# A change to a kernel

A Trainium2 kernel in raw Bass. Each change is traced through the code before it is run; then its result is given, and at the end why.

## The inputs

The reference program's inputs, by name, type and shape:

~~~text
x: float32 [128, 64, 128]
adj: int32 [128, 64, 64]
L0_gnn_W: float32 [128, 128]
L0_gnn_a: float32 [1, 256]
L0_ffn_Wq_pk: float32 [128, 1024]
L0_ffn_pk_keys: float32 [2, 128, 8, 64]
L0_ffn_Wq: float32 [128, 1024]
L0_ffn_keys_table: float32 [131072, 128]
L0_ffn_values_table: float32 [131072, 128]
L0_ffn_Wo: float32 [1024, 128]
L1_gnn_W_msg: float32 [128, 128]
L1_gnn_W_upd: float32 [128, 128]
L1_gnn_bias: float32 [128]
L1_ffn_attention_mask: float32 [8, 1, 1, 2048]
L1_ffn_wr: float32 [128, 1]
L1_ffn_br: float32 [1]
L1_ffn_w1: float32 [128, 512]
L1_ffn_b1: float32 [512]
L1_ffn_w2: float32 [512, 128]
L1_ffn_b2: float32 [128]
~~~

## The kernel

This version passes the check below. Parts that the changes do not touch are left out, as marked.

~~~python
from contextlib import ExitStack
import numpy as np
import concourse.bass as bass
from concourse import mybir
ALU = mybir.AluOpType
ACT = mybir.ActivationFunctionType
AX = mybir.AxisListType
F32 = mybir.dt.float32
U32 = mybir.dt.uint32
U8 = mybir.dt.uint8
I32 = mybir.dt.int32
P = 128
G = 64
D = 128
H = 8
TOPK = 16
NKEY = 128
DK = 64
HID = 512
HC = HID // P
KEPT = 31
SLOTS = 4
ROW_GROUPS = ((0, 5), (5, 11), (11, TOPK))
NG = len(ROW_GROUPS)
SIDE_HEAD = H - 1
SIDE = 5
SIDE_GROUPS = ((SIDE, 9), (9, 13), (13, TOPK))
ROW_BYTES = 2 * D * 4
SP_FETCHES = ([(j, q, q + 32) for j in (0, 1) for q in range(0, P, 32)]
              + [(4, 0, 32), (4, 32, 64), (4, 64, 96), (4, 96, 112)])
ACT_FETCHES = ([(j, q, q + 16) for j in (2, 3) for q in (0, 16)]
               + [(j, q, q + 12) for j in (2, 3) for q in range(32, P, 12)] + [(4, 112, P)])
SP_ROWS = sum(q1 - q0 for _, q0, q1 in SP_FETCHES)
ACT_ROWS = sum(q1 - q0 for _, q0, q1 in ACT_FETCHES)
assert SP_ROWS + ACT_ROWS == SIDE * P
TURNS = H * NG
HALF = HC // 2
QUAD = 4
EPS = 1e-5
NEG_EDGE = -1.0e9
NEG_CAUSAL = -1.0e30
NEG_TAKEN = -3.0e38
GELU_C = 1.5957691216057308
GELU_A = 0.044715
BLOCKS = ((0, 1, 0, 8), (1, 1, 0, 4), (2, 2, 0, 2), (4, 4, 0, 1),
          (0, 1, 8, 8), (1, 1, 4, 4), (2, 2, 2, 3), (4, 4, 1, 2), (8, 8, 0, 1))
CAND = sum(ni * nj for _, ni, _, nj in BLOCKS)
NEAR = sum(ni * nj for _, ni, _, nj in BLOCKS[:4])
PLACE = 2.0 ** 15
class Tile:
    def __init__(self, i, p):
        self.i, self.p, self.n = i, p, i * 2 + p
    def next(self):
        return Tile(self.i, 1) if self.p == 0 else Tile(self.i + 1, 0)
    def prev(self):
        return Tile(self.i, 0) if self.p == 1 else Tile(self.i - 1, 1)
class Steps:
    def __init__(self, eng, sem):
        self.eng, self.sem, self.count = eng, sem, 0
    def mark(self, ins):
        self.count += 1
        ins.then_inc(self.sem, 1)
    def settle(self):
        self.eng.wait_ge(self.sem, self.count)
    def then(self, ins):
        self.mark(ins)
        self.settle()
    def restart(self):
        self.settle()
        self.eng.sem_clear(self.sem)
        self.count = 0
def pool_groups(h):
    return SIDE_GROUPS if h == SIDE_HEAD else ROW_GROUPS
def build(nc, x, adj, gat_wT, gat_a, wq_pk, keysT, wq, table, wo, w_msg, w_upd, bias, wr, br, w1, b1, w2, b2, out):
    TILES = x.shape[0] // P
    ctx = ExitStack()
    with ctx:
        def sb(name, shape, dt=F32):
            return ctx.enter_context(nc.sbuf_tensor(name, shape, dt))
        def bank(name):
            return ctx.enter_context(nc.psum_tensor(name, [P, 4, P], F32))
        def sem(name):
            return ctx.enter_context(nc.semaphore(name))
        def sems(name, n):
            return [sem(f"{name}{i}") for i in range(n)]
        ident = sb("ident", [P, P])
        ident_g = sb("ident_g", [P, G])
        before_g = sb("before_g", [P, G])
        before = sb("before", [P, P])
        causal = sb("causal", [P, P])
        neg_edge = sb("neg_edge", [P, G])
        place_i = sb("place_i", [P, CAND], I32)
        place = sb("place", [P, CAND])
        head_i = sb("head_i", [P, H], I32)
        head_row = sb("head_row", [P, H])
        gat_w_sb = sb("gat_w_sb", [P, D])
        a_cols = sb("a_cols", [P, 2])
        a_left = sb("a_left", [P, P])
        a_right = sb("a_right", [P, P])
        wq_pk_sb = sb("wq_pk_sb", [P, 2 * H * DK])
        keys_sb = sb("keys_sb", [P, H, 2, NKEY])
        wq_sb = sb("wq_sb", [P, H * D])
        wo_sb = sb("wo_sb", [P, H, D])
        w_msg_sb = sb("w_msg_sb", [P, D])
        w_upd_sb = sb("w_upd_sb", [P, D])
        bias_sb = sb("bias_sb", [P, D])
        wr_col = sb("wr_col", [P, 1])
        wr_sb = sb("wr_sb", [P, P])
        br_sb = sb("br_sb", [P, 1])
        w1_sb = sb("w1_sb", [P, HID])
        b1_sb = sb("b1_sb", [P, HC])
        w2_sb = sb("w2_sb", [P, HC, D])
        b2_sb = sb("b2_sb", [P, D])
        x_in = sb("x_in", [P, 2, D])
        adj_in = sb("adj_in", [P, 2, G], I32)
        adj_f = sb("adj_f", [P, 2, P])
        x1 = sb("x1", [P, 2, D])
        qT = sb("qT", [P, 2, H, P])
        row_idx = sb("row_idx", [P, 2, H, TOPK], U32)
        row_w = sb("row_w", [P, 2, H, TOPK])
        out_sb = sb("out_sb", [P, 2, D])
        ln_stats = sb("ln_stats", [P, 4, 6])
        ln_mv = sb("ln_mv", [P, 4, 2])
        ln_ve = sb("ln_ve", [P, 4])
        ln_log = sb("ln_log", [P, 4])
        ln_r0 = sb("ln_r0", [P, 4])
        ln_c = sb("ln_c", [P, 4])
        ln_r = sb("ln_r", [P, 4])
        xn = sb("xn", [P, 4, D])
        xnT = sb("xnT", [P, 4, P])
        gh_sb = sb("gh_sb", [P, D])
        ghT_sb = sb("ghT_sb", [P, P])
        no_edge = sb("no_edge", [P, G], I32)
        edge_raw = sb("edge_raw", [P, G])
        edge = sb("edge", [P, G])
        gat_negmax = sb("gat_negmax", [P, 1])
        gat_sum = sb("gat_sum", [P, 1])
        gat_rsum = sb("gat_rsum", [P, 1])
        gat_p = sb("gat_p", [P, P])
        gat_pT_sb = sb("gat_pT_sb", [P, P])
        qpT = sb("qpT", [P, H, P])
        best = sb("best", [P, 2 * QUAD, 2, TOPK])
        best_u = sb("best_u", [P, QUAD, 2, TOPK], U32)
        left = sb("left", [P, 4, NKEY])
        pair_left = sb("pair_left", [P, QUAD, CAND])
        top_s = sb("top_s", [P, QUAD, TOPK])
        top_u = sb("top_u", [P, QUAD, TOPK], U32)
        top_place = sb("top_place", [P, QUAD, TOPK])
        apart = sb("apart", [P, QUAD, TOPK // 2, CAND])
        row_f = sb("row_f", [P, QUAD, TOPK])
        top_d = sb("top_d", [P, QUAD, TOPK])
        top_e = sb("top_e", [P, QUAD, TOPK])
        top_sum = sb("top_sum", [P, QUAD])
        top_rsum = sb("top_rsum", [P, QUAD])
        rows = sb("rows", [P, SLOTS, TOPK, 2 * D])
        side = sb("side", [P, 2, SIDE, 2 * D])
        side_f = sb("side_f", [P, SIDE])
        side_at = sb("side_at", [SIDE, 2, P], U32)
        table_bytes = table.bitcast(U8).flatten()
        diag = sb("diag", [P, 2, TOPK, P])
        kT_sb = sb("kT_sb", [P, 2, P])
        kv_sb = sb("kv_sb", [P, 4, 2 * D])
        at_sm = sb("at_sm", [P, 2, P])
        at_negmax = sb("at_negmax", [P, 2])
        at_sum = sb("at_sum", [P, 2])
        at_rsum = sb("at_rsum", [P, 2])
        at_p = sb("at_p", [P, 2, P])
        at_pn = sb("at_pn", [P, 2, P])
        at_pT_sb = sb("at_pT_sb", [P, 2, P])
        at_oT_sb = sb("at_oT_sb", [P, H, P])
        x2 = sb("x2", [P, D])
        x3 = sb("x3", [P, D])
        mh_sb = sb("mh_sb", [P, D + 1])
        deg_c = sb("deg_c", [P, 3])
        upd_b = sb("upd_b", [P, D])
        node_sum = sb("node_sum", [P, D])
        wts = sb("wts", [P, G])
        wts_tmp = sb("wts_tmp", [P, G])
        own_w = sb("own_w", [P, 1])
        rank_gt = sb("rank_gt", [P, 1])
        rank_eq = sb("rank_eq", [P, 1])
        rank = sb("rank", [P, 1])
        scale_w = sb("scale_w", [P, 1])
        hid = sb("hid", [P, HC, P])
        hid_q = sb("hid_q", [P, HC, P])
        hid_a = sb("hid_a", [P, HC, P])
        hid_e = sb("hid_e", [P, HC, P])
        hid_g = sb("hid_g", [P, HC, P])
        y_sb = sb("y_sb", [P, D])
        ps_kv = [bank(f"ps_kv{i}") for i in range(2)]
        ps_sim = [bank(f"ps_sim{i}") for i in range(2)]
        ps_at = bank("ps_at")
        ps_c = bank("ps_c")
        ps_hid = bank("ps_hid")
        ps_pair = ctx.enter_context(nc.psum_tensor("ps_pair", [P, 2 * QUAD, G], F32))
        gat_consts_loaded = sem("gat_consts_loaded")
        consts_loaded = sem("consts_loaded")
        consts_made = sem("consts_made")
        consts_spread = sem("consts_spread")
        x_loaded = sems("x_loaded", 2)
        adj_loaded = sems("adj_loaded", 2)
        inputs_used = sem("inputs_used")
        stored = sems("stored", 2)
        var_ready = sems("var_ready", 4)
        rstd_ready = sems("rstd_ready", 4)
        xn_ready = sems("xn_ready", 4)
        xnT_psum = sems("xnT_psum", 4)
        xnT_ready = sems("xnT_ready", 4)
        gat_h = sem("gat_h")
        gat_h_sb = sem("gat_h_sb")
        gat_e = sem("gat_e")
        gat_e_sb = sem("gat_e_sb")
        gat_max = sem("gat_max")
        gat_exp = sem("gat_exp")
        gat_pT = sem("gat_pT")
        gat_pT_done = sem("gat_pT_done")
        gat_o = sem("gat_o")
        q_psum = sem("q_psum")
        q_copied = sem("q_copied")
        sim_ready = sem("sim_ready")
        sim_used = sem("sim_used")
        top_ready = sem("top_ready")
        top_exp = sem("top_exp")
        choice_ready = sem("choice_ready")
        rows_landed = [sems(f"rows_landed{h}_", NG) for h in range(H)]
        side_cols = sem("side_cols")
        side_psum = sem("side_psum")
        side_ready = sem("side_ready")
        sp_landed = sems("sp_landed", 2)
        act_landed = sems("act_landed", 2)
        side_done = sem("side_done")
        side_go = sem("side_go")
        pool_go = sem("pool_go")
        diag_ready = sem("diag_ready")
        kv_done = sem("kv_done")
        kv_copied = sem("kv_copied")
        at_kT = sem("at_kT")
        at_kT_done = sem("at_kT_done")
        at_s = sem("at_s")
        at_max = sem("at_max")
        at_exp = sem("at_exp")
        at_norm = sem("at_norm")
        at_pT = sem("at_pT")
        at_pT_done = sem("at_pT_done")
        at_oT = sem("at_oT")
        at_oT_done = sem("at_oT_done")
        mem_out = sem("mem_out")
        msg_h = sem("msg_h")
        msg_h_sb = sem("msg_h_sb")
        msg_sum = sem("msg_sum")
        ffn_in = sem("ffn_in")
        hid_ready = sem("hid_ready")
        hid_square = sem("hid_square")
        gelu_arg = sem("gelu_arg")
        gelu_exp = sem("gelu_exp")
        gelu_ready = sem("gelu_ready")
        ffn_out = sem("ffn_out")
        out_ready = sem("out_ready")
        vec_steps = sem("vec_steps")
        vec_go = sem("vec_go")
        act_steps = sem("act_steps")
        GAT_CONSTS = [(a_cols[:, :], gat_a), (gat_w_sb[:, :], gat_wT)]
        CONSTS = [
            (wq_pk_sb[:, :], wq_pk), (keys_sb[0:DK, :, 0, :], keysT[0:DK]), (keys_sb[DK:P, :, 1, :], keysT[DK:P]),
            (wq_sb[:, :], wq), (wo_sb[:, :, :], wo.rearrange("(h d) n -> d h n", d=D)),
            (w_msg_sb[:, :], w_msg), (w_upd_sb[:, :], w_upd), (bias_sb[:, :], bias.partition_broadcast(P)),
            (wr_col[:, :], wr), (br_sb[:, :], br.partition_broadcast(P)), (w1_sb[:, :], w1),
            (b1_sb[:, :], b1), (w2_sb[:, :, :], w2.rearrange("(c p) n -> p c n", p=P)),
            (b2_sb[:, :], b2.partition_broadcast(P)),
        ]
        MEMSETS = 10
        POOL_CONSTS = MEMSETS + 3
        SPREAD = 10
        T_NORM0, T_PROJECT, T_EDGES, T_SOFTMAX, T_MIX, T_NORM1, T_QUERIES = 1, 2, 3, 4, 5, 6, 7
        T_WO, T_NORM2, T_MESSAGES, T_SUMS, T_NORM3, T_HIDDEN, T_OUT = 4, 9, 10, 11, 12, 13, 15
        T_SIMS = (8, 9, 11, 13)
        T_MORE_QUERIES = (20, 21)
        T_KEYS = (8, 10, 12, 14)
        T_PAIRS = (12, 16)
        T_SIDE = 20
        T_FETCHES = tuple(range(21))
        def pair_at(prev, t, turn):
            k = turn // 6 - 1
            return (t, k, turn % 6) if k >= 0 else (prev, H // 2 - 1, turn % 6)
        block = ctx.enter_context(nc.Block())
        def addresses(kind, t, j, q0, q1):
            _, picks = nc.values_load_multi_w_load_instructions(
                side_at[j:j + 1, t.p, q0:q1], engines=(kind,), min_val=0, max_val=(H * NKEY * NKEY - 1) * ROW_BYTES,
                skip_runtime_bounds_check_because="it is made of two keys' numbers and a head's")
            return picks
        def fetch(queue, t, j, q, at):
            return queue.dma_start(side[q:q + 1, t.p, j, :].bitcast(U8), table_bytes[bass.ds(at, ROW_BYTES)].unsqueeze(0))
        @block.sync
        def _(sp):
            def load(t):
                sp.dma_start(x_in[:, t.p, :], x[bass.ds(t.n * P, P), :]).then_inc(x_loaded[t.p], 16)
                sp.dma_start(adj_in[:, t.p, :], adj[bass.ds(t.n * P, P), :]).then_inc(adj_loaded[t.p], 16)
            def side_rows(t):
                sp.wait_ge(side_ready, t.n + 1)
                sp.wait_ge(side_done, t.n + 1)
                sp.sem_inc(side_go, 1)
                for j, q0, q1 in SP_FETCHES:
                    picks = addresses(mybir.EngineType.SP, t, j, q0, q1)
                    for q in range(q0, q1):
                        fetch(sp, t, j, q, picks[q - q0]).then_inc(sp_landed[t.p], 16)
            def load_after(t):
                sp.wait_ge(inputs_used, t.n + 1)
                load(Tile(t.i + 1, t.p))
            def store(t):
                sp.wait_ge(out_ready, t.n + 1)
                sp.dma_start(out[bass.ds(t.n * P, P), :], out_sb[:, t.p, :]).then_inc(stored[t.p], 16)
# ... lines 312 to 374 left out
        def _(dve):
            own = Steps(dve, vec_steps)
            mark, then, settle = own.mark, own.then, own.settle
            V = nc.vector
            def norm_stats(t, j, src):
                then(V.bn_stats(ln_stats[:, j, :], src))
                then(V.bn_aggr(ln_mv[:, j, :], ln_stats[:, j, :]))
                V.tensor_scalar(ln_ve[:, j:j + 1], ln_mv[:, j, 1:2], EPS, None, ALU.add).then_inc(var_ready[j], 1)
            def norm_apply(t, j, src):
                ve, r0, c, r = (b[:, j:j + 1] for b in (ln_ve, ln_r0, ln_c, ln_r))
                dve.wait_ge(rstd_ready[j], t.n + 1)
                then(V.scalar_tensor_tensor(c, r0, r0, ve, ALU.mult, ALU.mult))
                then(V.tensor_scalar(c, c, -0.5, 1.5, ALU.mult, ALU.add))
                then(V.tensor_tensor(r, r0, c, ALU.mult))
                V.tensor_scalar(xn[:, j, :], src, ln_mv[:, j, 0:1], r, ALU.subtract, ALU.mult).then_inc(xn_ready[j], 1)
            def scores_max(t, k):
                dve.wait_ge(at_s, t.n * 4 + k + 1)
                then(V.tensor_tensor(at_sm[:, :, :], ps_at[:, 2:4, :],
                                     causal[:, :].unsqueeze(1).to_broadcast([P, 2, P]), ALU.add))
                V.tensor_reduce(at_negmax[:, :], at_sm[:, :, :], AX.X, ALU.max, negate=True).then_inc(at_max, 1)
            def scores_norm(t, k):
                dve.wait_ge(at_exp, t.n * 4 + k + 1)
                then(V.reciprocal(at_rsum[:, :], at_sum[:, :]))
                for b in range(2):
                    ins = V.tensor_scalar(at_pn[:, b, :], at_p[:, b, :], at_rsum[:, b:b + 1], None, ALU.mult)
                ins.then_inc(at_norm, 1)
            def f_norm0(t):
                dve.wait_ge(x_loaded[t.p], (t.i + 1) * 16)
                norm_stats(t, 0, x_in[:, t.p, :])
                norm_apply(t, 0, x_in[:, t.p, :])
            def f_edges(t):
                dve.wait_ge(adj_loaded[t.p], (t.i + 1) * 16)
                mark(V.tensor_scalar(no_edge[:, :], adj_in[:, t.p, :], 0.0, None, ALU.is_equal))
                dve.wait_ge(gat_e_sb, t.n + 1)
                then(V.scalar_tensor_tensor(edge[:, :], edge_raw[:, :], 0.2, edge_raw[:, :], ALU.mult, ALU.max))
                then(V.copy_predicated(edge[:, :], no_edge[:, :], neg_edge[:, :]))
                V.tensor_reduce(gat_negmax[:, :], edge[:, :], AX.X, ALU.max, negate=True).then_inc(gat_max, 1)
            def f_sum(t):
                dve.wait_ge(gat_exp, t.n + 1)
                mark(V.reciprocal(gat_rsum[:, :], gat_sum[:, :]))
            def f_residual(t):
                dve.wait_ge(gat_o, t.n + 1)
                settle()
                then(V.scalar_tensor_tensor(x1[:, t.p, :], ps_c[:, 1, :], gat_rsum[:, :], x_in[:, t.p, :],
                                            ALU.mult, ALU.add))
                norm_stats(t, 1, x1[:, t.p, :])
                norm_apply(t, 1, x1[:, t.p, :])
            def f_adjacency(t):
                for g in range(2):
                    r = slice(g * G, (g + 1) * G)
                    mark(V.tensor_copy(adj_f[r, t.p, r], adj_in[r, t.p, :]))
                settle()
                dve.sem_inc(inputs_used, 1)
            def keys_first(t, q):
                dve.wait_ge(sim_ready, t.n * 4 + q + 1)
                dve.sem_inc(vec_go, 1)
                for c in range(4):
                    e, side = 2 * (q % 2) + c % 2, c // 2
                    mark(V.max(best[:, e, side, 0:8], ps_sim[q % 2][:, c, :]))
                settle()
                for c in range(4):
                    e, side = 2 * (q % 2) + c % 2, c // 2
                    mark(V.match_replace(left[:, c, :], best[:, e, side, 0:8], ps_sim[q % 2][:, c, :], NEG_TAKEN))
# ... lines 438 to 440 left out
                    ins = V.max_index(best_u[:, e, side, 0:8], best[:, e, side, 0:8], ps_sim[q % 2][:, c, :])
                    if c < 3:
                        mark(ins)
                    else:
                        ins.then_inc(sim_used, 1)
                settle()
                for c in range(4):
                    e, side = 2 * (q % 2) + c % 2, c // 2
                    mark(V.max(best[:, e, side, 8:16], left[:, c, :]))
                settle()
                for c in range(4):
                    e, side = 2 * (q % 2) + c % 2, c // 2
                    mark(V.max_index(best_u[:, e, side, 8:16], best[:, e, side, 8:16], left[:, c, :]))
            def pair_scores(t, d):
                settle()
                dve.wait_ge(sim_used, t.n * 4 + 2 * d + 2)
                mark(V.tensor_copy(best[:, QUAD:2 * QUAD, 0, :], best_u[:, :, 0, :]))
                near = ps_pair[:, :, CAND:CAND + 8]
                mark(V.tensor_copy(near[:, 0:QUAD, :], best[:, 0:QUAD, 1, 0:8]))
                mark(V.tensor_scalar(near[:, QUAD:2 * QUAD, :], best_u[:, :, 1, 0:8], float(NKEY), None, ALU.mult))
                then(V.tensor_scalar(best[:, QUAD:2 * QUAD, 1, 8:16], best_u[:, :, 1, 8:16], float(NKEY), None,
                                     ALU.mult))
                at = 0
                for i0, ni, j0, nj in BLOCKS:
                    a = best[:, :, 0, i0:i0 + ni].unsqueeze(3).to_broadcast([P, 2 * QUAD, ni, nj])
                    b = (near[:, :, j0:j0 + nj] if j0 < 8 else best[:, :, 1, j0:j0 + nj]).unsqueeze(2).to_broadcast([P, 2 * QUAD, ni, nj])
                    o = ps_pair[:, :, at:at + ni * nj].rearrange("p e (i j) -> p e i j", i=ni)
                    mark(V.tensor_tensor(o, a, b, ALU.add))
                    at += ni * nj
                settle()
                mark(V.tensor_tensor(ps_pair[:, QUAD:2 * QUAD, 0:CAND], ps_pair[:, QUAD:2 * QUAD, 0:CAND],
                                     place[:, :].unsqueeze(1).to_broadcast([P, QUAD, CAND]), ALU.add))
            def pairs_first(t, d):
                for e in range(QUAD):
                    mark(V.max(top_s[:, e, 0:8], ps_pair[:, e, 0:CAND]))
                settle()
                for e in range(QUAD):
                    mark(V.match_replace(pair_left[:, e, :], top_s[:, e, 0:8], ps_pair[:, e, 0:CAND], NEG_TAKEN))
                for e in range(QUAD):
                    mark(V.max_index(top_u[:, e, 0:8], top_s[:, e, 0:8], ps_pair[:, e, 0:CAND]))
                settle()
            def pairs_rest(t, d):
                for e in range(QUAD):
                    mark(V.max(top_s[:, e, 8:16], pair_left[:, e, :]))
                settle()
                for e in range(QUAD):
                    mark(V.max_index(top_u[:, e, 8:16], top_s[:, e, 8:16], pair_left[:, e, :]))
                V.tensor_tensor(top_d[:, :, :], top_s[:, :, :], top_s[:, :, 0:1].to_broadcast([P, QUAD, TOPK]),
                                ALU.subtract).then_inc(top_ready, 1)
                settle()
                then(V.tensor_scalar(top_place[:, :, :], top_u[:, :, :], PLACE, None, ALU.mult))
            def pair_rows(t, d, half):
                ks = slice(half * 8, half * 8 + 8)
                n = (NEAR, CAND)[half]
                settle()
                then(V.tensor_tensor(
                    apart[:, :, :, 0:n], ps_pair[:, QUAD:2 * QUAD, 0:n].unsqueeze(2).to_broadcast([P, QUAD, 8, n]),
                    top_place[:, :, ks].unsqueeze(3).to_broadcast([P, QUAD, 8, n]), ALU.subtract))
                mark(V.tensor_reduce(row_f[:, :, ks], apart[:, :, :, 0:n], AX.X, ALU.min, apply_absolute_value=True))
            def pair_weights(t, d):
                hs = slice(QUAD * d, QUAD * (d + 1))
                settle()
                mark(V.tensor_tensor(row_idx[:, t.p, hs, :], row_f[:, :, :],
                                     head_row[:, hs].unsqueeze(2).to_broadcast([P, QUAD, TOPK]), ALU.add))
                if SIDE_HEAD // QUAD == d:
                    V.tensor_scalar(side_f[:, :], row_f[:, SIDE_HEAD % QUAD, 0:SIDE],
                                    float(SIDE_HEAD * NKEY * NKEY), None, ALU.add).then_inc(side_cols, 1)
                dve.wait_ge(top_exp, t.n * 2 + d + 1)
                then(V.tensor_reduce(top_sum[:, :], top_e[:, :, :], AX.X, ALU.add))
                then(V.reciprocal(top_rsum[:, :], top_sum[:, :]))
                V.tensor_tensor(row_w[:, t.p, hs, :], top_e[:, :, :],
                                top_rsum[:, :].unsqueeze(2).to_broadcast([P, QUAD, TOPK]),
                                ALU.mult).then_inc(choice_ready, 1)
            def side_addresses(t):
                dve.wait_ge(side_psum, t.n + 1)
                V.tensor_scalar(side_at[:, t.p, :], ps_hid[0:SIDE, 0, :], float(ROW_BYTES), None,
                                ALU.mult).then_inc(side_ready, 1)
            def t_residual(t):
                dve.wait_ge(mem_out, t.n + 1)
                then(V.tensor_tensor(x2[:, :], ps_hid[:, 0, :], x1[:, t.p, :], ALU.add))
                norm_stats(t, 2, x2[:, :])
                norm_apply(t, 2, x2[:, :])
            def t_sums(t):
                dve.wait_ge(msg_sum, t.n + 1)
                deg = ps_c[:, 0, 0:1]
                mark(V.tensor_scalar(deg_c[:, 0:1], deg, 1.0, None, ALU.max))
                mark(V.tensor_scalar(deg_c[:, 1:2], deg, 0.0, None, ALU.is_gt))
                mark(V.tensor_tensor(upd_b[:, :], ps_c[:, 2, :], bias_sb[:, :], ALU.add))
                settle()
                then(V.reciprocal(deg_c[:, 2:3], deg_c[:, 0:1]))
                then(V.tensor_tensor(deg_c[:, 0:1], deg_c[:, 1:2], deg_c[:, 2:3], ALU.mult))
                then(V.scalar_tensor_tensor(node_sum[:, :], ps_c[:, 3, :], deg_c[:, 0:1], upd_b[:, :],
                                            ALU.mult, ALU.add))
                then(V.scalar_tensor_tensor(x3[:, :], node_sum[:, :], 0.0, x2[:, :], ALU.max, ALU.add))
                norm_stats(t, 3, x3[:, :])
                norm_apply(t, 3, x3[:, :])
            def t_hidden(t):
                dve.wait_ge(ffn_in, t.n + 1)
                for half in range(2):
                    cs = slice(half * HALF, (half + 1) * HALF)
                    V.tensor_tensor(hid[:, cs, :], ps_hid[:, cs, :],
                                    b1_sb[:, cs].unsqueeze(2).to_broadcast([P, HALF, P]), ALU.add).then_inc(hid_ready, 1)
                for g in range(2):
                    r = slice(g * G, (g + 1) * G)
                    mark(V.tensor_scalar(wts[r, :], ps_c[r, 1, r], br_sb[r, :], None, ALU.add))
            def t_gelu_arg(t):
                for half in range(2):
                    cs = slice(half * HALF, (half + 1) * HALF)
                    dve.wait_ge(hid_square, t.n * 2 + half + 1)
                    then(V.tensor_tensor(hid_a[:, cs, :], hid_q[:, cs, :], hid[:, cs, :], ALU.mult))
                    V.tensor_scalar(hid_a[:, cs, :], hid_a[:, cs, :], -50.0, -GELU_C, ALU.max,
                                    ALU.mult).then_inc(gelu_arg, 1)
                then(V.scalar_tensor_tensor(wts_tmp[:, :], wts[:, :], 1.0, ident_g[:, :], ALU.mult, ALU.mult,
                                            accum_out=own_w[:, :]))
                then(V.tensor_scalar(wts_tmp[:, :], wts[:, :], own_w[:, :], None, ALU.is_gt, ALU.add,
                                     accum_out=rank_gt[:, :]))
                then(V.scalar_tensor_tensor(wts_tmp[:, :], wts[:, :], own_w[:, :], before_g[:, :], ALU.is_equal,
                                            ALU.mult, accum_out=rank_eq[:, :]))
                then(V.tensor_tensor(rank[:, :], rank_gt[:, :], rank_eq[:, :], ALU.add))
                mark(V.scalar_tensor_tensor(scale_w[:, :], rank[:, :], KEPT - 0.5, own_w[:, :], ALU.is_lt, ALU.mult))
            def t_gelu(t):
                for half in range(2):
                    cs = slice(half * HALF, (half + 1) * HALF)
                    dve.wait_ge(gelu_exp, t.n * 2 + half + 1)
                    then(V.reciprocal(hid_e[:, cs, :], hid_e[:, cs, :]))
                    V.tensor_tensor(hid_g[:, cs, :], hid[:, cs, :], hid_e[:, cs, :], ALU.mult).then_inc(gelu_ready, 1)
            def t_out(t):
                dve.wait_ge(ffn_out, t.n + 1)
                then(V.tensor_tensor(y_sb[:, :], ps_c[:, 2, :], b2_sb[:, :], ALU.add))
                then(V.scalar_tensor_tensor(y_sb[:, :], y_sb[:, :], scale_w[:, :], xn[:, 3, :], ALU.mult, ALU.add))
                dve.wait_ge(stored[t.p], (t.i + 1) * 16)
                V.tensor_tensor(out_sb[:, t.p, :], y_sb[:, :], x3[:, :], ALU.add).then_inc(out_ready, 1)
            def step(prev, t, nxt):
                for turn in range(TURNS):
                    of, k, part = pair_at(prev, t, turn)
                    if of and part == 1:
                        scores_max(of, k)
                        scores_norm(of, k)
                    if nxt:
                        if turn == T_NORM0 - 1: f_norm0(nxt)
                        if turn == T_EDGES: f_edges(nxt)
                        if turn == T_SOFTMAX: f_sum(nxt)
                        if turn == T_MIX: f_residual(nxt)
                    if prev:
                        if turn == T_WO: t_residual(prev)
                        if turn == T_SUMS: t_sums(prev)
                        if turn == T_HIDDEN: t_hidden(prev)
                        if turn == T_HIDDEN + 1:
                            t_gelu_arg(prev)
                            t_gelu(prev)
                        if turn == T_OUT: t_out(prev)
                    if nxt:
                        if turn == T_SUMS: f_adjacency(nxt)
                        for d in range(2):
                            if turn == T_PAIRS[d]: pair_scores(nxt, d)
                            if turn == T_PAIRS[d] + 1: pairs_first(nxt, d)
                            if turn == T_PAIRS[d] + 2:
                                pairs_rest(nxt, d)
                                pair_rows(nxt, d, 0)
                            if turn == T_PAIRS[d] + 3:
                                pair_rows(nxt, d, 1)
                                pair_weights(nxt, d)
                        if turn == T_SIDE: side_addresses(nxt)
                        for q in range(4):
                            if turn == T_KEYS[q]: keys_first(nxt, q)
                            if turn == T_KEYS[q] + 1: keys_rest(nxt, q)
                own.restart()
            def begin(t):
                f_norm0(t)
                f_edges(t)
                f_sum(t)
                f_residual(t)
                f_adjacency(t)
                dve.wait_ge(consts_loaded, 16 * len(CONSTS))
                V.tensor_copy(wr_sb[:, :], wr_col[:, 0:1].to_broadcast([P, P])).then_inc(consts_spread, 1)
                dve.wait_ge(consts_spread, SPREAD)
                for d in range(2):
                    for q in (2 * d, 2 * d + 1):
                        keys_first(t, q)
                        keys_rest(t, q)
                    pair_scores(t, d)
                    pairs_first(t, d)
                    pairs_rest(t, d)
                    pair_rows(t, d, 0)
                    pair_rows(t, d, 1)
                    pair_weights(t, d)
                side_addresses(t)
                own.restart()
            def end(t):
                scores_max(t, H // 2 - 1)
                scores_norm(t, H // 2 - 1)
                t_residual(t)
                t_sums(t)
                t_hidden(t)
                t_gelu_arg(t)
                t_gelu(t)
                t_out(t)
            dve.wait_ge(consts_made, POOL_CONSTS)
            dve.wait_ge(gat_consts_loaded, 16 * len(GAT_CONSTS))
            V.tensor_copy(a_left[:, :], a_cols[:, 0:1].to_broadcast([P, P])).then_inc(consts_spread, 1)
            V.tensor_copy(a_right[:, :], a_cols[:, 1:2].to_broadcast([P, P])).then_inc(consts_spread, 1)
            V.tensor_scalar(place[:, :], place_i[:, :], PLACE, None, ALU.mult).then_inc(consts_spread, 1)
            V.tensor_scalar(head_row[:, :], head_i[:, :], float(NKEY * NKEY), None, ALU.mult).then_inc(consts_spread, 1)
            for g in range(2):
                r = slice(g * G, (g + 1) * G)
                V.tensor_copy(ident_g[r, :], ident[r, r]).then_inc(consts_spread, 1)
                V.tensor_copy(before_g[r, :], before[r, r]).then_inc(consts_spread, 1)
            V.memset(causal[G:P, 0:G], NEG_CAUSAL).then_inc(consts_spread, 1)
            first, last = Tile(0, 0), Tile(TILES // 2 - 1, 1)
            begin(first)
            step(None, first, first.next())
            with dve.Fori(0, TILES // 2 - 1) as i:
                step(Tile(i, 0), Tile(i, 1), Tile(i + 1, 0))
                step(Tile(i, 1), Tile(i + 1, 0), Tile(i + 1, 1))
            step(last.prev(), last, None)
            end(last)
        @block.scalar
        def _(act):
            own = Steps(act, act_steps)
            A = nc.scalar
            def rstd(t, j):
                act.wait_ge(var_ready[j], t.n + 1)
                own.then(A.activation(ln_log[:, j:j + 1], ln_ve[:, j:j + 1], ACT.Ln))
                A.activation(ln_r0[:, j:j + 1], ln_log[:, j:j + 1], ACT.Exp, scale=-0.5).then_inc(rstd_ready[j], 1)
            def copy_xnT(t, j):
                act.wait_ge(xnT_psum[j], t.n + 1)
                A.copy(xnT[:, j, :], ps_c[:, 0, :]).then_inc(xnT_ready[j], 1)
            def diagonals(t, h, group, between=None):
                j0, j1 = ROW_GROUPS[group]
                q = q1 = 0
                if between:
                    tf, n = between
                    if n == 0:
                        act.wait_ge(side_ready, tf.n + 1)
                        act.wait_ge(side_done, tf.n + 1)
                        act.sem_inc(side_go, 1)
                    jf, q, q1 = ACT_FETCHES[n]
                    q0, picks = q, addresses(mybir.EngineType.Activation, tf, jf, q, q1)
                if group == 0 and h % QUAD == 0:
                    act.wait_ge(choice_ready, t.n * 2 + h // QUAD + 1)
                for j in range(j0, j1):
                    ins = A.activation(diag[:, h % 2, j, :], ident[:, :], ACT.Copy, scale=row_w[:, t.p, h, j:j + 1])
                    if j1 == TOPK and j == j1 - 1:
                        ins.then_inc(diag_ready, 1)
                    upto = q1 if j == j1 - 1 else min(q1, q + 2)
                    for q in range(q, upto):
                        fetch(act, tf, jf, q, picks[q - q0]).then_inc(act_landed[tf.p], 16)
                    q = upto
            def copy_kv(t, h):
                act.wait_ge(kv_done, t.n * H + h + 1 + SLOTS)
                A.copy(kv_sb[:, h % 4, :], ps_kv[h % 2][:, 0:2, :].rearrange("p a b -> p (a b)")).then_inc(kv_copied, 1)
            def copy_kT(t, k):
                act.wait_ge(at_kT, t.n * 4 + k + 1)
                A.copy(kT_sb[:, :, :], ps_at[:, 0:2, :]).then_inc(at_kT_done, 1)
            def scores_exp(t, k):
                act.wait_ge(at_max, t.n * 4 + k + 1)
                for b in range(2):
                    ins = A.activation(at_p[:, b, :], at_sm[:, b, :], ACT.Exp, bias=at_negmax[:, b:b + 1],
                                       accum_out=at_sum[:, b:b + 1])
                ins.then_inc(at_exp, 1)
            def copy_pT(t, k):
                act.wait_ge(at_pT, t.n * 4 + k + 1)
                A.copy(at_pT_sb[:, :, :], ps_at[:, 0:2, :]).then_inc(at_pT_done, 1)
            def copy_oT(t, k):
                act.wait_ge(at_oT, t.n * 4 + k + 1)
                A.copy(at_oT_sb[:, 2 * k:2 * k + 2, :], ps_at[:, 2:4, :]).then_inc(at_oT_done, 1)
            def f_copies(t):
                act.wait_ge(gat_h, t.n + 1)
                own.mark(A.copy(ghT_sb[:, :], ps_c[:, 2, :]))
                A.copy(gh_sb[:, :], ps_c[:, 1, :]).then_inc(gat_h_sb, 1)
            def f_edges(t):
                act.wait_ge(gat_e, t.n + 1)
                for g in range(2):
                    r = slice(g * G, (g + 1) * G)
                    ins = A.copy(edge_raw[r, :], ps_c[r, 3, r])
                ins.then_inc(gat_e_sb, 1)
                act.wait_ge(gat_max, t.n + 1)
                for g in range(2):
                    r = slice(g * G, (g + 1) * G)
                    ins = A.activation(gat_p[r, r], edge[r, :], ACT.Exp, bias=gat_negmax[r, :],
                                       accum_out=gat_sum[r, :])
                ins.then_inc(gat_exp, 1)
            def f_softmax(t):
                act.wait_ge(gat_pT, t.n + 1)
                A.copy(gat_pT_sb[:, :], ps_c[:, 0, :]).then_inc(gat_pT_done, 1)
            def f_queries(t, part, u):
                act.wait_ge(q_psum, t.n * 4 + part + 1)
                if part < 2:
                    dst, s = qpT[:, 4 * part:4 * part + 4, :], 1.0
                else:
                    dst, s = qT[:, t.p, 4 * (part - 2):4 * (part - 2) + 4, :], float(D) ** -0.5
                A.mul(dst, ps_sim[part % 2][:, :, :], s).then_inc(q_copied, 1)
            def top_exps(t, d):
                act.wait_ge(top_ready, t.n * 2 + d + 1)
                A.activation(top_e[:, :, :], top_d[:, :, :], ACT.Exp).then_inc(top_exp, 1)
            def t_messages(t):
                act.wait_ge(msg_h, t.n + 1)
                A.copy(mh_sb[:, 0:D], ps_c[:, 1, :]).then_inc(msg_h_sb, 1)
            def t_square(t, half):
                act.wait_ge(hid_ready, t.n * 2 + half + 1)
                cs = slice(half * HALF, (half + 1) * HALF)
                own.then(A.activation(hid_q[:, cs, :], hid[:, cs, :], ACT.Square))
                A.activation(hid_q[:, cs, :], hid_q[:, cs, :], ACT.Copy, bias=1.0, scale=GELU_A).then_inc(hid_square, 1)
            def t_exp(t, half):
                act.wait_ge(gelu_arg, t.n * 2 + half + 1)
                cs = slice(half * HALF, (half + 1) * HALF)
                own.then(A.activation(hid_e[:, cs, :], hid_a[:, cs, :], ACT.Exp))
                A.activation(hid_e[:, cs, :], hid_e[:, cs, :], ACT.Copy, bias=1.0).then_inc(gelu_exp, 1)
            def step(prev, t, nxt):
                for turn in range(TURNS):
                    h, group = divmod(turn, NG)
                    if h + 1 < H:
                        diagonals(t, h + 1, group, (t, T_FETCHES.index(turn)) if turn in T_FETCHES else None)
                    elif nxt:
                        diagonals(nxt, 0, group)
                    of, k, part = pair_at(prev, t, turn)
                    if of:
                        if part == 0: copy_kT(of, k)
                        if part == 1: scores_exp(of, k)
                        if part == 2: copy_pT(of, k)
                        if part == 3: copy_oT(of, k)
                    if group == NG - 1:
                        copy_kv(t, h)
                    if nxt:
                        if turn == T_NORM0 - 1: rstd(nxt, 0)
                        if turn == T_NORM0: copy_xnT(nxt, 0)
                        if turn == T_PROJECT: f_copies(nxt)
                        if turn == T_EDGES: f_edges(nxt)
                        if turn == T_SOFTMAX: f_softmax(nxt)
                        if turn == T_MIX: rstd(nxt, 1)
                        if turn == T_NORM1: copy_xnT(nxt, 1)
                        if turn == T_QUERIES:
                            f_queries(nxt, 0, 0)
                            f_queries(nxt, 1, 1)
                    if prev:
                        if turn == T_WO: rstd(prev, 2)
                        if turn == T_NORM2: copy_xnT(prev, 2)
                        if turn == T_MESSAGES: t_messages(prev)
                        if turn == T_SUMS: rstd(prev, 3)
                        if turn == T_NORM3: copy_xnT(prev, 3)
                        if turn == T_HIDDEN:
                            t_square(prev, 0)
                            t_square(prev, 1)
                        if turn == T_HIDDEN + 1:
                            t_exp(prev, 0)
                            t_exp(prev, 1)
                    if nxt:
                        for part in (2, 3):
                            if turn == T_MORE_QUERIES[part - 2]: f_queries(nxt, part, part + 2)
                        for d in range(2):
                            if turn == T_PAIRS[d] + 2: top_exps(nxt, d)
                own.restart()
            def begin(t):
                rstd(t, 0)
                copy_xnT(t, 0)
                f_copies(t)
                f_edges(t)
                f_softmax(t)
                rstd(t, 1)
                copy_xnT(t, 1)
                f_queries(t, 0, 0)
                f_queries(t, 1, 1)
                for d in range(2):
                    top_exps(t, d)
                    if d == 0:
                        for group in range(NG):
                            diagonals(t, 0, group)
                f_queries(t, 2, 4)
                f_queries(t, 3, 5)
                own.restart()
            def end(t):
                copy_kT(t, H // 2 - 1)
                scores_exp(t, H // 2 - 1)
                copy_pT(t, H // 2 - 1)
                copy_oT(t, H // 2 - 1)
                rstd(t, 2)
                copy_xnT(t, 2)
                t_messages(t)
                rstd(t, 3)
                copy_xnT(t, 3)
                t_square(t, 0)
                t_square(t, 1)
                t_exp(t, 0)
                t_exp(t, 1)
            A.preload_act_table_set("natural_log_exp_and_others")
            act.wait_ge(consts_made, POOL_CONSTS)
            first, last = Tile(0, 0), Tile(TILES // 2 - 1, 1)
            begin(first)
            step(None, first, first.next())
            with act.Fori(0, TILES // 2 - 1) as i:
                step(Tile(i, 0), Tile(i, 1), Tile(i + 1, 0))
                step(Tile(i, 1), Tile(i + 1, 0), Tile(i + 1, 1))
            step(last.prev(), last, None)
            end(last)
        @block.tensor
        def _(pe):
            T = nc.tensor
            def mm(out, lhsT, rhs, start=True, stop=True):
                return T.matmul(out, lhsT, rhs, start=start, stop=stop)
            def turn_xn(t, j):
                pe.wait_ge(xn_ready[j], t.n + 1)
                T.transpose(ps_c[:, 0, :], xn[:, j, :], ident[:, :]).then_inc(xnT_psum[j], 1)
# ... lines 843 to 861 left out
            def turn_k(t, k, first=False):
                pe.wait_ge(kv_copied, t.n * H + 2 * k + 2 + 2)
                if not first:
                    pe.wait_ge(at_oT_done, t.n * 4 + k)
                for b in range(2):
                    ins = T.transpose(ps_at[:, b, :], kv_sb[:, (2 * k + b) % 4, 0:D], ident[:, :])
                ins.then_inc(at_kT, 1)
            def scores(t, k):
                pe.wait_ge(q_copied, t.n * 4 + 4)
                pe.wait_ge(at_kT_done, t.n * 4 + k + 1)
                for b in range(2):
                    ins = mm(ps_at[:, 2 + b, :], qT[:, t.p, 2 * k + b, :], kT_sb[:, b, :])
                ins.then_inc(at_s, 1)
            def turn_p(t, k):
                pe.wait_ge(at_norm, t.n * 4 + k + 1)
                for b in range(2):
                    ins = T.transpose(ps_at[:, b, :], at_pn[:, b, :], ident[:, :])
                ins.then_inc(at_pT, 1)
            def attend(t, k):
                pe.wait_ge(at_pT_done, t.n * 4 + k + 1)
                for b in range(2):
                    ins = mm(ps_at[:, 2 + b, :], kv_sb[:, (2 * k + b) % 4, D:2 * D], at_pT_sb[:, b, :])
                ins.then_inc(at_oT, 1)
            def f_project(t):
                pe.wait_ge(xnT_ready[0], t.n + 1)
                mm(ps_c[:, 1, :], xnT[:, 0, :], gat_w_sb[:, :])
                mm(ps_c[:, 2, :], gat_w_sb[:, :], xnT[:, 0, :]).then_inc(gat_h, 1)
            def f_edges(t):
                pe.wait_ge(gat_h_sb, t.n + 1)
                mm(ps_c[:, 3, :], ghT_sb[:, :], a_left[:, :], stop=False)
                mm(ps_c[:, 3, :], a_right[:, :], ghT_sb[:, :], start=False).then_inc(gat_e, 1)
            def f_softmax(t):
                pe.wait_ge(gat_exp, t.n + 1)
                T.transpose(ps_c[:, 0, :], gat_p[:, :], ident[:, :]).then_inc(gat_pT, 1)
            def f_mix(t):
                pe.wait_ge(gat_pT_done, t.n + 1)
                mm(ps_c[:, 1, :], gat_pT_sb[:, :], gh_sb[:, :]).then_inc(gat_o, 1)
            def f_queries(t, part, first=False):
                if part < 2:
                    pe.wait_ge(xnT_ready[1], t.n + 1)
                    if not first:
                        pe.wait_ge(q_copied, t.n * 4 - 1 + part)
                else:
                    pe.wait_ge(sim_used, t.n * 4 + part + 1)
                w = wq_pk_sb if part < 2 else wq_sb
                for c in range(4):
                    n = 4 * (part % 2) + c
                    ins = mm(ps_sim[part % 2][:, c, :], w[:, n * P:(n + 1) * P], xnT[:, 1, :])
                ins.then_inc(q_psum, 1)
            def similarities(t, q):
                if q < 2:
                    pe.wait_ge(q_copied, t.n * 4 + 2)
                else:
                    pe.wait_ge(sim_used, t.n * 4 + q - 1)
                for side in range(2):
                    chunk = 4 * side + q
                    ins = mm(ps_sim[q % 2][:, 2 * side:2 * side + 2, :].rearrange("p a b -> p (a b)"),
                             qpT[:, chunk, :], keys_sb[:, chunk, :, :].rearrange("p a b -> p (a b)"))
                ins.then_inc(sim_ready, 1)
            def turn_side(t):
                pe.wait_ge(side_cols, t.n + 1)
                T.transpose(ps_hid[0:SIDE, 0, :], side_f[:, :], ident[:, :]).then_inc(side_psum, 1)
            def t_wo(t, behind):
                pe.wait_ge(at_oT_done, t.n * 4 + 4)
                pe.wait_ge(side_ready, t.n + 1 + behind)
                for h in range(H):
                    ins = mm(ps_hid[:, 0, :], at_oT_sb[:, h, :], wo_sb[:, h, :], start=h == 0, stop=h == H - 1)
                ins.then_inc(mem_out, 1)
            def t_messages(t):
                pe.wait_ge(xnT_ready[2], t.n + 1)
                mm(ps_c[:, 2, :], xnT[:, 2, :], w_upd_sb[:, :])
                mm(ps_c[:, 1, :], xnT[:, 2, :], w_msg_sb[:, :]).then_inc(msg_h, 1)
            def t_sums(t):
                pe.wait_ge(msg_h_sb, t.n + 1)
                mm(ps_c[:, 3, :], adj_f[:, t.p, :], mh_sb[:, 0:D])
                mm(ps_c[:, 0, 0:1], adj_f[:, t.p, :], mh_sb[:, D:D + 1]).then_inc(msg_sum, 1)
            def t_hidden(t):
                pe.wait_ge(xnT_ready[3], t.n + 1)
                mm(ps_c[:, 1, :], wr_sb[:, :], xnT[:, 3, :])
                for c in range(HC):
                    ins = mm(ps_hid[:, c, :], w1_sb[:, c * P:(c + 1) * P], xnT[:, 3, :])
                ins.then_inc(ffn_in, 1)
            def t_out(t):
                for c in range(HC):
                    if c % HALF == 0:
                        pe.wait_ge(gelu_ready, t.n * 2 + c // HALF + 1)
                    ins = mm(ps_c[:, 2, :], hid_g[:, c, :], w2_sb[:, c, :], start=c == 0, stop=c == HC - 1)
                ins.then_inc(ffn_out, 1)
            def step(prev, t, nxt):
# ... lines 951 to 999 left out
            def end(t):
                turn_k(t, H // 2 - 1)
                scores(t, H // 2 - 1)
                turn_p(t, H // 2 - 1)
                attend(t, H // 2 - 1)
                t_wo(t, 0)
                turn_xn(t, 2)
                t_messages(t)
                t_sums(t)
                turn_xn(t, 3)
                t_hidden(t)
                t_out(t)
# ... lines 1012 to 1025 left out
def layout(x, adj, L0_gnn_W, L0_gnn_a, L0_ffn_Wq_pk, L0_ffn_pk_keys, L0_ffn_Wq, L0_ffn_keys_table,
# ... lines 1027 to 1032 left out
    return {
# ... lines 1034 to 1038 left out
        "wr": c(L1_ffn_wr), "br": c(L1_ffn_br), "w1": c(L1_ffn_w1),
        "b1": c(np.asarray(L1_ffn_b1).reshape(HC, P).T), "w2": c(L1_ffn_w2), "b2": c(L1_ffn_b2),
    }
def kernel(**inputs):
# ... lines 1043 to 1049 left out
    args = [nc.dram_tensor(k, a.shape, mybir.dt.from_np(a.dtype), kind="ExternalInput").ap()
            for k, a in arrays.items()]
    out = nc.dram_tensor("out_dram", (shape[0] * shape[1], shape[2]), F32, kind="ExternalOutput").ap()
# ... lines 1053 to 1056 left out
~~~

## The check

Each version is built for the chip and then run in the instruction-level simulator with its race detector on. The run must end, and the outputs must be finite and agree with the reference within bounds. A version can fail by a data race, a semaphore race, a deadlock, NaN or inf, wrong values, a read of memory that it has not written, or a refusal by the build. The simulator fills memory that was never written with NaN and refuses most reads of bytes that still belong to an earlier tile.

## Change 1, to the kernel above

~~~diff
--- before.py
+++ after.py
@@ -181,7 +181,6 @@
         rank_eq = sb("rank_eq", [P, 1])
         rank = sb("rank", [P, 1])
         scale_w = sb("scale_w", [P, 1])
-        hid = sb("hid", [P, HC, P])
         hid_q = sb("hid_q", [P, HC, P])
         hid_a = sb("hid_a", [P, HC, P])
         hid_e = sb("hid_e", [P, HC, P])
@@ -192,6 +191,7 @@
         ps_at = bank("ps_at")
         ps_c = bank("ps_c")
         ps_hid = bank("ps_hid")
+        hid = ps_hid
         ps_pair = ctx.enter_context(nc.psum_tensor("ps_pair", [P, 2 * QUAD, G], F32))
         gat_consts_loaded = sem("gat_consts_loaded")
         consts_loaded = sem("consts_loaded")
@@ -538,7 +538,7 @@
                 dve.wait_ge(ffn_in, t.n + 1)
                 for half in range(2):
                     cs = slice(half * HALF, (half + 1) * HALF)
-                    V.tensor_tensor(hid[:, cs, :], ps_hid[:, cs, :],
+                    V.tensor_tensor(hid[:, cs, :], hid[:, cs, :],
                                     b1_sb[:, cs].unsqueeze(2).to_broadcast([P, HALF, P]), ALU.add).then_inc(hid_ready, 1)
                 for g in range(2):
                     r = slice(g * G, (g + 1) * G)
~~~

### Trace

1. The hunks.
- Hunk 1 drops the SBUF buffer `hid`, [P, 4, 128] F32, 2048 bytes per partition.
- Hunk 2 adds `hid = ps_hid`, so the name now means the PSUM tensor `bank("ps_hid")`, [P, 4, P] F32. No new semaphore is added.
- Hunk 3 makes `t_hidden` on Vector add `b1_sb` in place, over cs = 0:2 and then 2:4. Other users of the name are moved silently: `t_square` (Scalar), and `t_gelu_arg` and `t_gelu` (Vector).

2. Space and naming. SBUF shrinks by 2048 bytes. PSUM holds ps_kv (2), ps_sim (2), ps_at, ps_c, ps_hid and ps_pair. Each is 4\*128\*4 = 8\*64\*4 = 2048 bytes, which makes 8 banks as before. `hid` is bound before any block function uses it. Nothing is refused here.

3. Operand legality.
- `V.tensor_tensor(hid[:, cs, :], hid[:, cs, :], b1_sb...)` has one PSUM input, one SBUF input and an fp32 PSUM output.
- `hid_a = hid_q * hid` and `hid_g = hid * hid_e` each take one PSUM input as well. The Trainium skill's PSUM page allows at most one PSUM tensor input to a Vector instruction, and 4-byte writes.
- Scalar's Square may read PSUM. All are legal. In-place is elementwise at identical addresses, and PSUM excludes the two-port modes, so no overlap trouble arises from them.

4. Who overwrites ps_hid before the last `hid` read? In a middle step, `t_gelu(prev)` runs at turn 14. The next printed PE writer is `turn_side`, which waits `side_cols` >= t.n + 1. Vector raises that in `pair_weights(nxt, 1)` at turn 19, after `t_gelu`. In that turn-14 call the last PSUM read carries `gelu_ready`, and PE's `t_out` waits t.n\*2 + 2 before finishing. The later `t_wo` of another tile follows `t_out` on PE. In `end(last)` nothing follows. The PE order inside `step` is left out, but the `side_cols` wait and the Vector order suffice for the side transpose. The values survive until their last read.

5. Do the matmuls still overlap Vector's write? `t_hidden` on PE puts `ffn_in` on the last of four matmuls, and Vector waits `ffn_in` >= t.n + 1 first. For tile 0 that is 1. Matmuls complete in order, so this side is closed.

6. Does Scalar touch the bank while Vector still does? Take tile 0. Vector issues half 0, reading and writing ps_hid[:, 0:2, :], with `.then_inc(hid_ready, 1)`, giving 1. It then issues half 1, reading and writing ps_hid[:, 2:4, :], with no wait between them.
- Scalar's `t_square(t, 0)` does `act.wait_ge(hid_ready, t.n * 2 + half + 1)`, which is 1, and is released when half 0 completes. Its Square reads ps_hid[:, 0:2, :] over all 128 partitions.
- No wait orders that Square against Vector's half 1. The byte ranges are disjoint (bytes 0–1023 against 1024–2047), but the bank and all four quadrants are the same.
- The PSUM page in the Trainium skill says that two of TensorE, ScalarE and VectorE on one bank and quadrant at once collide, even at disjoint columns, and must be guarded by bank. The formerly harmless two-half pipeline is now an unordered access pair.

7. Is there a second such pair? `t_square(t, 1)` waits `hid_ready` >= 2 and reads ps_hid[:, 2:4, :]. Vector's `t_gelu_arg` for half 0 waits only `hid_square` >= 1, raised before Scalar's second Square. Vector's `hid_a = hid_q * hid` then reads ps_hid[:, 0:2, :] beside Scalar's Square of half 1. These are reads against reads in one bank, which the same page counts as a collision. For tile 1 the counts are 3 and 4, and the shape repeats; the last tile repeats it in `end`.

8. Does `t_gelu` conflict? It waits `gelu_exp` 1, and Scalar reaches `t_exp(prev, 0)` only after both squares. `own.then` settles each Square before the next instruction. Scalar no longer reads ps_hid by then, so this place holds.

9. Does the surrounding code already leave same-bank pairs unordered? In ps_at, `scores_max` waits `at_s`, which follows `at_kT_done`, so Scalar's copy is over. In ps_c, the reads by Vector in `t_sums` precede `xn_ready[3]`, on which PE's next transpose waits. The printed handoffs go by bank, so step 6 is a new kind of pair here.

10. Weighing. Values, waits and space hold: no deadlock, no stale bytes. The fault met first is Vector's half-1 bias add against Scalar's half-0 Square, in the first tile to reach `t_hidden`. No semaphore orders them on any schedule. The read-read pair follows. The forecast is a race by PSUM bank conflict; the remaining doubt is whether disjoint columns of one bank are reported.

Verdict before the run: it fails with a data race (chance of passing: 10 in 100).

### Result

The version failed with a data race.

~~~text
PsumBankConflict: PSUM bank conflict (core 0): Activation READ(ps_hid) and the earlier DVE WRITE(ps_hid) both use PSUM bank 6, partitions 0-31, and nothing orders them: the earlier instruction is DVE instruction #532 and engine Activation is only synchronized with DVE instructions through #531.
Prior Instruction I-8546 : DVE TensorTensor out=[dt.float32@ps_hid_set+256:[[512, 128], [1, 256]]] in=[dt.float32@ps_hid_set+256:[[512, 128], [1, 256]], dt.float32@b1_sb_set+2:[[4, 128], [1, 2], [0, 128]]] op=AluOpType.add  update:S[hid_ready]++1
Current Instruction I-11255 : ACT Activation wait:S[hid_ready]>=R[Activation_tmp_11252] out=[dt.float32@hid_q_set:[[512, 128], [1, 256]]] in=[dt.float32@ps_hid_set:[[512, 128], [1, 256]], 0, 1, 0] func=ActivationFunctionType.Square  update:S[act_steps]++1
~~~

## Trying a fix

Step 6 found it: DVE #532 is the bias add of half 1 (`ps_hid_set+256`), while the Square's `hid_ready` wait synchronizes Activation only through #531, half 0. Bank 6 is shared. Step 7's `hid_square` pair needs the same cure: both waits must count both halves.

~~~diff
--- before.py
+++ after.py
@@ -547,5 +547,5 @@
                 for half in range(2):
                     cs = slice(half * HALF, (half + 1) * HALF)
-                    dve.wait_ge(hid_square, t.n * 2 + half + 1)
+                    dve.wait_ge(hid_square, t.n * 2 + 2)
                     then(V.tensor_tensor(hid_a[:, cs, :], hid_q[:, cs, :], hid[:, cs, :], ALU.mult))
                     V.tensor_scalar(hid_a[:, cs, :], hid_a[:, cs, :], -50.0, -GELU_C, ALU.max,
@@ -738,5 +738,5 @@
                 A.copy(mh_sb[:, 0:D], ps_c[:, 1, :]).then_inc(msg_h_sb, 1)
             def t_square(t, half):
-                act.wait_ge(hid_ready, t.n * 2 + half + 1)
+                act.wait_ge(hid_ready, t.n * 2 + 2)
                 cs = slice(half * HALF, (half + 1) * HALF)
                 own.then(A.activation(hid_q[:, cs, :], hid[:, cs, :], ACT.Square))
~~~

Both Squares now follow both bias adds, and Vector's multiplies follow both Squares, so bank 6 passes whole from one engine to the other. Each tile still adds two to either semaphore, and neither engine awaits the other inside its pair, so no cycle or count error appears. No buffer grows. The remaining risk is a `ps_hid` conflict with a matmul at a left-out place in PE's `step`; the printed `gelu_ready` and `side_cols` waits argue against it. Chance of passing: 93 in 100.

The patched version passed the check.

The run confirms that no reported race remains and that the counts end without deadlock; the patched version was not run on a chip. The patch cures the fault by ordering the accesses. It gives up the overlap between Vector's and Scalar's halves at both handoffs and keeps the whole move to PSUM. The `hid_square` hunk was not tested alone. The left-out part of PE's `step` brought no failure.

## Why change 1 failed

The deciding rule is the one on the Trainium skill's PSUM page: accesses of two engines to one bank and quadrant must be ordered, even at disjoint columns. Before the change `hid` lay in SBUF, where the halves shared no bytes and no such bank rule applied.

The fault could show on a chip: the page measures such collisions as an error with status 1004, with colliding reads mostly getting wrong data; a write that collided only with a read landed intact. Whether these accesses overlap in time on a chip was not run.

The trace in hindsight. Step 6 decided it, and the message bears it out. Step 7's second pair stands by the code and the PSUM page; no run reported it, and the patched version orders it too.

Step 4 rested partly on the left-out PE order in `step`; the passing run reported nothing against it. The first result settles step 10's doubt: disjoint columns of one bank are reported.

To carry over. When an SBUF buffer handed between Vector and Scalar in halves is moved into one PSUM bank, check each half-count wait by bank and quadrant, reads against reads included, because disjoint columns no longer separate the engines.
